# A change to a kernel

A Trainium2 kernel in raw Bass. Each change is traced through the code before it is run; then its result is given, and at the end why.

## The inputs

The reference program's inputs, by name, type and shape:

~~~text
x: float32 [3125, 256]
src: int32 [50000]
dst: int32 [50000]
edge_attr_64: float32 [50000, 64]
edge_weight: float32 [50000]
L0_gnn_W: float32 [256, 256]
L0_gnn_att_src: float32 [8, 32]
L0_gnn_att_dst: float32 [8, 32]
L0_gnn_bias: float32 [256]
L0_gnn_ln_w: float32 [256]
L0_gnn_ln_b: float32 [256]
L0_ffn_router_w: float32 [8, 256]
L0_ffn_w1: float32 [8, 256, 256]
L0_ffn_b1: float32 [8, 256]
L0_ffn_w2: float32 [8, 256, 256]
L0_ffn_b2: float32 [8, 256]
L1_gnn_W1: float32 [256, 576]
L1_gnn_b1: float32 [256]
L1_gnn_W2: float32 [256, 256]
L1_gnn_b2: float32 [256]
L1_gnn_W_ih: float32 [768, 256]
L1_gnn_b_ih: float32 [768]
L1_gnn_W_hh: float32 [768, 256]
L1_gnn_b_hh: float32 [768]
L1_ffn_router_w: float32 [32, 256]
L1_ffn_router_b: float32 [32]
L1_ffn_W1: float32 [32, 256, 64]
L1_ffn_b1: float32 [32, 64]
L1_ffn_W2: float32 [32, 64, 256]
L1_ffn_b2: float32 [32, 256]
L2_gnn_weight: float32 [256, 256]
L2_gnn_bias: float32 [256]
L2_ffn_Wr: float32 [256, 8]
L2_ffn_br: float32 [8]
L2_ffn_W1: float32 [8, 256, 256]
L2_ffn_b1: float32 [8, 256]
L2_ffn_g1: float32 [8, 256]
L2_ffn_be1: float32 [8, 256]
L2_ffn_m1: float32 [8, 256]
L2_ffn_v1: float32 [8, 256]
L2_ffn_W2: float32 [8, 256, 256]
L2_ffn_b2: float32 [8, 256]
L2_ffn_g2: float32 [8, 256]
L2_ffn_be2: float32 [8, 256]
L2_ffn_m2: float32 [8, 256]
L2_ffn_v2: float32 [8, 256]
L2_ffn_Wo: float32 [8, 256, 256]
L2_ffn_bo: float32 [8, 256]
L3_gnn_c1_w1: float32 [256, 256]
L3_gnn_c1_b1: float32 [256]
L3_gnn_c1_w2: float32 [256, 256]
L3_gnn_c1_b2: float32 [256]
L3_gnn_c1_g: float32 [256]
L3_gnn_c1_b: float32 [256]
L3_gnn_bn1_g: float32 [256]
L3_gnn_bn1_b: float32 [256]
L3_gnn_c2_w1: float32 [256, 256]
L3_gnn_c2_b1: float32 [256]
L3_gnn_c2_w2: float32 [256, 256]
L3_gnn_c2_b2: float32 [256]
L3_gnn_c2_g: float32 [256]
L3_gnn_c2_b: float32 [256]
L3_gnn_bn2_g: float32 [256]
L3_gnn_bn2_b: float32 [256]
L3_ffn_gate_w: float32 [256, 16]
L3_ffn_gate_b: float32 [16]
L3_ffn_w1: float32 [16, 256, 512]
L3_ffn_b1: float32 [16, 512]
L3_ffn_w2: float32 [16, 512, 256]
L3_ffn_b2: float32 [16, 256]
L3_ffn_gamma: float32 [256]
L3_ffn_beta: float32 [256]
~~~

## The kernel

This version passes the check below. Parts that the changes do not touch are left out, as marked.

~~~python
from contextlib import ExitStack, contextmanager
import concourse.bass as bass
from concourse import mybir
F32 = mybir.dt.float32
I32 = mybir.dt.int32
BF16 = mybir.dt.bfloat16
ALU = mybir.AluOpType
ACT = mybir.ActivationFunctionType
AX = mybir.AxisListType.X
N, D, E = 3125, 256, 50000
P = 125
NB = N // P
K = D // 128
EC = E // P
NT = (E + NB * 127) // 128 + 1
NT += -NT % 32
SLOTS = NT * 128
G = 8
GROUPS = NT // G
# ... lines 20 to 30 left out
class Chain:
    def __init__(self, eng, sem, base=0):
        self.eng, self.sem, self.base, self.n = eng, sem, base, 0
        self.meanwhile = None
    def step(self, ins):
        ins.then_inc(self.sem, 1)
        self.n += 1
    def sync(self):
        self.eng.wait_ge(self.sem, self.base + self.n)
    def link(self, ins):
        self.step(ins)
        if self.meanwhile:
            self.meanwhile()
        self.sync()
    def loop(self, i, per):
        body = Chain(self.eng, self.sem, self.base + self.n + i * per)
        body.per = per
# ... lines 48 to 59 left out
def phase(nc, name):
    with nc.cleanup_on_exit(), ExitStack() as ctx:
        def sb(what, shape, dt=F32):
            return ctx.enter_context(nc.sbuf_tensor(f"{name}_{what}", shape, dt))
# ... lines 64 to 74 left out
def move_rows(eng, to, from_, sem):
    eng.dma_start(to[SPLIT:P], from_[SPLIT:P]).then_inc(sem, 16)
    eng.dma_start(to[0:SPLIT], from_[0:SPLIT]).then_inc(sem, 16)
LEAD = 5
def move_rows_behind(eng, to, from_, sem, made):
    for t in range(0, NB, LEAD):
        eng.wait_ge(made, t + LEAD)
        move_rows(eng, to[:, t:t + LEAD], from_[:, t:t + LEAD], sem)
# ... lines 83 to 105 left out
EW = 2 + D
PADS = SLOTS - E
PADC = -(-PADS // P)
SC = EC + PADC
SG = 4
# ... lines 111 to 132 left out
def pad_lanes(c):
    return min(P, PADS - c * P)
class Ranking:
    def __init__(self, S, sb, sem, name, bank, addr, blk):
        self.name, self.bank, self.addr, self.blk = name, bank, addr, blk
        self.key = sb(f"{name}_key", [P, EC])
        self.counted, self.based, self.step = sem(f"{name}_counted"), sem(f"{name}_based"), sem(f"{name}_step")
        self.ge = S.acc[:].rearrange("p t c -> p (t c)").bitcast(BF16)[:, 0:(NB + 1) * EC]\
            .rearrange("p (b e) -> p b e", e=EC)
        self.onehot = S.xn[:].rearrange("p t c -> p (t c)").bitcast(BF16)[:, 0:NB * EC]\
            .rearrange("p (b e) -> p b e", e=EC)
        h = (NB + 1) // 2
        first = S.xT[0:P].rearrange("p k n -> p (k n)")[:, 0:h * EC].rearrange("p (b e) -> p b e", e=EC)
        second = S.acc[:].rearrange("p t c -> p (t c)")[:, 0:(NB - h) * EC].rearrange("p (b e) -> p b e", e=EC)
# ... lines 147 to 152 left out
    def dve(self, dve, S, T, meanwhile=None):
        ch = Chain(dve, self.step)
# ... lines 155 to 157 left out
        for b in range(1, NB):
            ch.step(dve.tensor_scalar(ge[:, b, :], self.key[:], float(P * b), None, ALU.is_ge))
# ... lines 160 to 166 left out
        for b0, b1, cum in self.cum:
            ch.step(dve.tensor_copy(T.count[:, b0:b1], cum[:, :, EC - 1]))
# ... lines 169 to 180 left out
        ch.link(dve.tensor_scalar(T.base[:], T.start[0:P], 128.0, -1.0, ALU.mult, ALU.add))
        ch.step(dve.tensor_tensor_scan(T.pads_upto[:], T.one_t[:, 0:NB], T.free[:], 0.0, ALU.mult, ALU.add))
        ch.link(dve.tensor_tensor(T.base[:], T.base[:], S.ps[0:P, self.bank, 32:32 + NB], ALU.add))
        ch.link(dve.tensor_tensor(T.pads_upto[:], T.pads_upto[:], T.free[:], ALU.subtract))
        for b0, b1, cum in self.cum:
            for b in range(b0, b1):
                ch.step(dve.scalar_tensor_tensor(cum[:, b - b0, :], cum[:, b - b0, :], T.base[:, b:b + 1],
# ... lines 188 to 192 left out
        for n, (b0, b1, cum) in enumerate(self.cum):
            ch.step(dve.tensor_reduce(T.pos[:, n, 0:EC], cum.rearrange("p b e -> p e b"), AX, ALU.add))
        ch.step(dve.tensor_reduce(T.pos[:, 0, EC:SC], T.pad_terms[:].rearrange("p b e -> p e b"), AX, ALU.add))
        ch.sync()
        pos = T.pos[:, 0, :]
        ch.step(dve.tensor_tensor(pos[:, 0:EC], pos[:, 0:EC], T.pos[:, 1, 0:EC], ALU.add))
        ch.link(dve.tensor_tensor(pos[:, EC:SC], pos[:, EC:SC], T.pad_no[:], ALU.add))
        ch.link(dve.tensor_copy(T.hi_i[:], pos))
        ch.link(dve.tensor_scalar(T.hi_i[:], T.hi_i[:], 7, None, ALU.arith_shift_right))
# ... lines 202 to 208 stand in the diff
        ch.link(dve.tensor_scalar(self.blk[:], T.iota_t[:], T.start[:, 1:2], None, ALU.is_ge))
        for b in range(2, NB):
            ch.link(dve.scalar_tensor_tensor(self.blk[:], T.iota_t[:], T.start[:, b:b + 1], self.blk[:],
                                             ALU.is_ge, ALU.add))
        ch.link(dve.tensor_copy(S.blk[self.name][:], self.blk[0:1, :]))
class EdgeScatter:
# ... lines 215 to 222 stand in the diff
        self.groups, self.columns = 0, 0
    def load(self, sp, columns):
        view = self.S.edge_rows.rearrange("(p t) w -> p t w", p=P)
        for k in range(self.groups, self.groups + columns // SG):
# ... lines 227 to 233 stand in the diff
            k, m = c // SG, c % SG
            r = k % self.RING
            if m == 0:
                pool.wait_ge(self.loaded[r], ROWS_IN * (k // self.RING + 1))
                pool.sem_inc(self.go, 1)
            pool.indirect_dma_start(
                out=self.S.records["src"],
                out_offset=bass.IndirectOffsetOnAxis(ap=self.addr[:, c:c + 1], axis=0),
                in_=self.stage[:, r, m, :], in_offset=None).then_inc(self.scattered[r], 16)
        self.columns += columns
    def rest(self):
        return EC - self.columns
    def unloaded(self):
# ... lines 247 to 253 stand in the diff
                in_=self.pad[0:n, :], in_offset=None).then_inc(self.pads_out, 16)
        for r in range(self.RING):
            pool.wait_ge(self.scattered[r], 16 * SG * len(range(r, EC // SG, self.RING)))
        pool.wait_ge(self.pads_out, 16 * PADC)
class Tables:
    pass
def front(nc, S, A, scatter, gat):
    place, ntiles = place_vectors()
    S.column = {name: tile * 128 + at for name, (tile, at, _) in place.items()}
    AGROUPS = EC // AG
    node, most = gat.node, gat.most
    with phase(nc, "front") as (sb, sem):
        vec = sb("vec", [128, ntiles, 128])
        turned, loads, jobs, stores = turning(nc, S, A, sb, TURNED)
        vec_zero, consts, pads_set = sem("vec_zero"), sem("consts"), sem("pads_set")
        keys_in, loaded, blocks_turned, blocks_copied, stored = (
            sem(x) for x in ("keys_in", "loaded", "blocks_turned", "blocks_copied", "stored"))
# ... lines 271 to 276 left out
            loads.append((vec[at:at + rows, tile, :], src))
        T = Tables()
        T.one_t, T.ones_p, T.before = sb("one_t", [128, EC]), sb("ones_p", [P, 128]), sb("before", [P, P])
        T.iota_t, T.pad_no = sb("iota_t", [128, NT]), sb("pad_no", [P, PADC])
        T.count, T.total, T.free = sb("count", [P, NB]), sb("total", [128, NB]), sb("free", [128, NB])
        T.tiles_i, T.tiles = sb("tiles_i", [128, NB], I32), sb("tiles", [128, NB])
# ... lines 283 to 294 stand in the diff
            sem(x) for x in ("keys_ready", "staged", "scattered", "back_in", "taken"))
        attr, attr_t = sb("attr", [P, AR, AG, ED]), sb("attr_t", [ED, 2, AG, P])
        ring = sb("edge_ring", [P, ER, AG, EW])
        attr_in = [sem(f"attr_in{r}") for r in range(AR)]
        rows_stored = [sem(f"edge_rows_stored{r}") for r in range(ER)]
        attr_turned, attr_out, edge_product, edge_out = (
# ... lines 301 to 311 left out
        with nc.Block() as block:
            @block.sync
            def _(sp):
                sp.dma_start(key_i[:, 0], A["dst"].rearrange("(p t) -> p t", p=P)).then_inc(keys_in, 16)
                sp.dma_start(key_i[:, 1], A["src"].rearrange("(p t) -> p t", p=P)).then_inc(keys_in, 16)
                sp.dma_start(weight[:], A["edge_weight"].rearrange("(p t) -> p t", p=P)).then_inc(keys_in, 16)
# ... lines 318 to 320 left out
                for g in range(AR):
                    move_rows(sp, attr[:, g], attributes[:, g * AG:(g + 1) * AG, :], attr_in[g])
                move_rows(sp, S.x, A["x"].rearrange("(t p) d -> p t d", p=P), x_in)
# ... lines 324 to 332 left out
                for g in range(AGROUPS):
                    if g + AR < AGROUPS:
                        sp.wait_ge(attr_turned, g + 1)
                        move_rows(sp, attr[:, g % AR], attributes[:, (g + AR) * AG:(g + AR + 1) * AG, :],
                                  attr_in[g % AR])
                    sp.wait_ge(edge_out, 3 * (g + 1))
                    move_rows(sp, out[:, g * AG:(g + 1) * AG, :], ring[:, g % ER], rows_stored[g % ER])
                sp.wait_ge(blocks_copied, len(jobs))
                for to, from_ in stores:
                    sp.dma_start(to, from_).then_inc(stored, 16)
                sp.wait_ge(evacuated, NB)
# ... lines 344 to 350 stand in the diff
                for r in range(ER):
                    sp.wait_ge(rows_stored[r], ROWS_IN * len(range(r, AGROUPS, ER)))
            @block.gpsimd
            def _(pool):
                pool.memset(T.before[:], 1.0).then_inc(consts, 1)
                pool.memset(S.ident[:], 0.0).then_inc(consts, 1)
                pool.memset(S.ident_b[:], 0.0).then_inc(consts, 1)
                pool.iota(T.pad_no[:], pattern=[[P, PADC]], base=0, channel_multiplier=1,
                          allow_small_or_imprecise_dtypes=True).then_inc(consts, 1)
                pool.iota(T.iota_t[:], pattern=[[1, NT]], base=0, channel_multiplier=0,
# ... lines 361 to 367 stand in the diff
                                   base=0, pattern=[[-1, 128]], channel_multiplier=1).then_inc(consts, 1)
                pool.affine_select(out=S.ident_b[:], in_=S.ident_b[:], compare_op=ALU.not_equal, fill=1.0,
                                   base=0, pattern=[[-1, 128]], channel_multiplier=1).then_inc(consts, 1)
                pool.memset(vec[:], 0.0).then_inc(vec_zero, 1)
                pool.memset(pad[:], 0.0).then_inc(pads_set, 1)
                pool.memset(scatter.pad[:], 0.0).then_inc(pads_set, 1)
                pool.wait_ge(pads_set, 2)
                pool.memset(pad[:, 1:2], PAD_KEY).then_inc(pads_set, 1)
                pool.memset(scatter.pad[:, 0:1], PAD_KEY).then_inc(pads_set, 1)
                pool.wait_ge(pads_set, 4)
# ... lines 378 to 391 stand in the diff
                    if j >= 4:
                        pe.wait_ge(blocks_copied, j - 3)
                    pe.transpose(S.ps[0:cols, j % 4, 0:rows], from_, S.ident[0:rows, 0:rows])\
                        .then_inc(blocks_turned, 1)
                src.pe(pe, S, T)
# ... lines 397 to 436 left out
                        ins.then_inc(product, 1)
            @block.scalar
            def _(act):
                for j, (_, to, rows, cols) in enumerate(jobs):
                    act.wait_ge(blocks_turned, j + 1)
# ... lines 442 to 448 stand in the diff
                            act.wait_ge(edge_product, 2 * (g - 1))
                        act.wait_ge(attr_turned, g + 1)
                        act.copy(attr_t[:, g % 2], S.ps[0:ED, g % 2, 0:AG * P].rearrange("c (t e) -> c t e", e=P))\
                           .then_inc(attr_out, 1)
                    if g >= 1:
# ... lines 454 to 457 left out
                        act.copy(ring[:, h % ER, :, 0:2], stage[:, at, 0:2]).then_inc(edge_out, 1)
                        for t in range(0, AG, 2):
                            act.wait_ge(edge_product, 2 * h + t // 2 + 1)
                            act.copy(ring[:, h % ER, t:t + 2, 2:EW],
# ... lines 462 to 470 left out
                        act.wait_ge(product, t + 1)
                        act.copy(S.acc[:, t, 0:D].rearrange("p (c h) -> p h c", h=HEADS),
                                 S.ps[0:P, 3 + t % 3, 0:D].rearrange("p (h c) -> p h c", h=HEADS)).then_inc(evacuated, 1)
            @block.vector
            def _(dve):
# ... lines 476 to 485 stand in the diff
                    keys.link(dve.tensor_copy(stage[:, :, 2], weight[:]))
                dst.dve(dve, S, T, records)
                dve.sem_inc(staged, 1)
                dst.blocks(dve, S, T)
                ln = Chain(dve, ln_step)
# ... lines 491 to 521 left out
                dve.wait_ge(back_in, 16)
                dve.tensor_copy(S.end["dst"][:], back[:, :, 0]).then_inc(taken, 1)
                dve.tensor_copy(S.edge_w[:], back[:, :, 2]).then_inc(taken, 1)
                dve.scalar_tensor_tensor(S.local["dst"][:], dst.blk[:], -float(P), back[:, :, 1],
                                         ALU.mult, ALU.add).then_inc(taken, 1)
                dve.wait_ge(taken, 3)
def layer_norm(nc, S, name, turn=True, early_stats=None, on_sync=None, on_scalar=None):
# ... lines 529 to 574 left out
def inverse_root(ch, dve, S, src, eps, var, root, inv, var_ready, root_ready, n=1):
# ... lines 576 to 583 left out
class Group:
# ... lines 585 to 592 left out
    def since(self, back):
        assert isinstance(self.n, int) or self.least >= back
        return self.least >= back
    def tile_since(self, t, back):
        assert isinstance(self.n, int) or self.least * G + t >= back
        return self.least * G + t >= back
def pipeline(eng, *stages, groups=GROUPS, written_out=False):
    def step(i, g):
        for lag, stage in stages:
            n = U * i + (g - lag)
            if not isinstance(i, int):
                stage(Group(n, (g - lag) % U, i + (g - lag) // U, 2 * U + g - lag))
            elif 0 <= n < groups:
                stage(Group(n, n % U, n // U, n))
# ... lines 607 to 615 left out
def gather_groups(pool, ends, table, rows, free, gathered, go, after=None):
    for n in range(GROUPS):
# ... lines 618 to 620 left out
        for t in range(G):
            pool.indirect_dma_start(
                out=rows[:, n % U, t, :], out_offset=None, in_=table,
                in_offset=bass.IndirectOffsetOnAxis(ap=ends[:, n * G + t:n * G + t + 1], axis=0))\
# ... lines 625 to 629 left out
def one_hots(dve, S, q, onehot, local, selected):
    dve.tensor_tensor(onehot[:, q.slot % onehot.shape[1]], bc_mid(S.iota[:, 0:P], G), bc(local[:, q.tiles()], P),
# ... lines 632 to 634 left out
def accumulate(dve, S, q, ids, width, banks, summed, added, tiles=range(G)):
# ... lines 636 to 642 left out
def turn(pe, S, q, bank, onehot_b, selected, turned, turned_out, banks=2):
# ... lines 644 to 650 left out
def widen(act, S, q, bank, onehot_b, onehot, onehot_t, turned, turned_out, banks=2):
# ... lines 652 to 656 left out
class BlockIds:
    def __init__(self, nc, eng, blk, first=0, count=G):
        self.nc, self.engine, self.blk, self.first, self.count = nc, eng.engine, blk, first, count
    def of(self, q, t):
        if t == 0:
            _, self.values = self.nc.values_load_multi_w_load_instructions(
                self.blk[0:1, bass.ds(q.n * G + self.first, self.count)], engines=[self.engine], min_val=0, max_val=NB - 1,
# ... lines 664 to 676 left out
def gat(nc, S, A, tables, edges):
    ends, local, blk = S.end["dst"], S.local["dst"], S.blk["dst"]
    NEG = -float(2 ** 100)
# ... lines 680 to 682 left out
    with phase(nc, "gat") as (sb, sem):
# ... lines 684 to 686 left out
        ch = Chain(None, dve_step)
# ... lines 688 to 695 left out
        with nc.Block() as block, ExitStack() as ctx:
            def mb(what, shape, dt=F32):
                return ctx.enter_context(nc.sbuf_tensor(f"gat_{what}", shape, dt))
# ... lines 699 to 710 left out
            def _(sp):
# ... lines 712 to 714 left out
                move_rows(sp, own_rows, h_rows[:, 0:NB - 1], own_in)
                move_rows(sp, own_last, h_rows[:, NB - 1], own_in)
                sp.wait_ge(own_in, 2 * ROWS_IN)
            @block.gpsimd
            def _(pool):
                gather_groups(pool, ends, S.rows, rows, summed, gathered, go, lambda: edges.scatter(pool, 6))
            @block.vector
            def _(dve):
                early, late, sums = (BlockIds(nc, dve, blk, *x) for x in ((0, H), (H, H), (0, G)))
# ... lines 724 to 731 left out
                def select(q):
# ... lines 733 to 736 left out
                    one_hots(dve, S, q, onehot_b, local, selected)
                def greatest(half, ids):
                    def stage(q):
# ... lines 740 to 754 left out
                    return stage
# ... lines 756 to 782 left out
                def add_up(tiles):
                    def stage(q):
# ... lines 785 to 799 left out
                    return stage
# ... lines 801 to 804 left out
            def _(act):
                def evacuate(tiles):
                    def stage(q):
# ... lines 808 to 852 left out
            def _(pe):
                ids = BlockIds(nc, pe, blk)
                pe.wait_ge(tables_ready, 1)
                def spread_tile(t):
                    def stage(q):
# ... lines 858 to 872 left out
                def sum_of(t):
                    def stage(q):
# ... lines 875 to 967 left out
def expert_weights(nc, S, A, name, n, rule, weights, bias, comb, comb_t, b2=None, target=None, base=None,
                   picked=None, edges=None, early=None, onto=None, on_sync=None, on_scalar=None):
    with phase(nc, name) as (sb, sem):
# ... lines 971 to 976 left out
        ring = comb_t.shape[1] // P if comb_t is not None else 0
# ... lines 978 to 983 left out
        loaded, product, exp_ready, exp_done, combined, turned, emptied, biased, added = (
            sem(x) for x in ("loaded", "product", "exp_ready", "exp_done", "combined", "turned", "emptied",
                             "biased", "added"))
# ... lines 987 to 991 left out
        with nc.Block() as block:
# ... lines 993 to 1045 left out
            def _(dve):
# ... lines 1047 to 1068 left out
                if rule != "soft":
# ... lines 1070 to 1087 left out
                    ids = bc_mid(S.iota[0:P, 0:n], NB)
# ... lines 1089 to 1096 left out
                if base is not None and not isinstance(base, str):
                    ch.link(dve.tensor_tensor(target, target, base, ALU.add))
                if b2 is not None:
                    for t in range(NB):
# ... lines 1101 to 1104 left out
                        elif base is not None:
# ... lines 1106 to 1111 left out
def experts(nc, S, name, steps, w_first, w_second, w_last, F, act_first, act_second, comb, target,
            masked=None, edges=None, stats=None, b2=None):
    KF = F // 128
    deep = w_second is not None
    BANKS = 2 if (deep or masked is not None) else 4
    with phase(nc, name) as (sb, sem):
# ... lines 1118 to 1121 left out
        consts = sb("consts", [128, 2, len(act_first.tables) + len(act_second.tables if deep else ()), KF])
# ... lines 1123 to 1125 left out
        loaded = [sem(f"weights_loaded{h}") for h in range(2)]
# ... lines 1127 to 1140 left out
        with nc.Block() as block:
            if edges:
                @block.gpsimd
                def _(pool):
                    edges.scatter(pool, edges.rest())
                    edges.finish(pool)
            @block.sync
            def _(sp):
                def biases():
                    move_rows(sp, b2_s.rearrange("p e d -> p (e d)"), row(b2.rearrange("e d -> (e d)")), b2_in)
# ... lines 1151 to 1154 left out
                for e in range(steps if edges else 0):
                    h = e % 2
                    if e >= 2:
                        sp.wait_ge(done[h], e // 2)
                        columns = edges.unloaded() // (steps - e)
                        edges.load(sp, columns - columns % SG if e + 1 < steps else edges.unloaded())
# ... lines 1161 to 1250 left out
            def _(act):
                def layer(i, j, src_sem, out_sem, out, bank0, fn, n0, free_after):
                    h, c = items[j]
                    at, width = cols(c)
                    for f in range(KF):
# ... lines 1256 to 1259 left out
                        mine = [consts[:, h, n0 + n, f:f + 1] for n in range(len(fn.tables))]
# ... lines 1261 to 1269 left out
                def fetch(i, h):
# ... lines 1271 to 1275 left out
                    for n, (table, at) in enumerate(tables):
                        src = table[:, bass.ds(e * KF + at, KF)] if later(i) else table[:, at + e * KF:at + (e + 1) * KF]
                        ins = act.copy(consts[:, h, n, :], src)
# ... lines 1279 to 1293 left out
            def _(dve):
# ... lines 1295 to 1301 left out
                for i in peeled(dve, PER):
                    for j in range(NI + (1 if masked is not None else 0)):
# ... lines 1304 to 1310 left out
                        for t in chunk_blocks(c):
                            m = h * NB + t
                            src, dst = S.ps[0:P, 4 + m % 4, 0:D], target[:, t, 0:D]
# ... lines 1314 to 1317 left out
                            dve.scalar_tensor_tensor(dst, bias, gate, dst, ALU.mult, ALU.add).then_inc(based, 1)
                            dve.wait_ge(last, i * 2 * NB + m + 1)
                            dve.wait_ge(based, i * 2 * NB + m + 1)
                            dve.scalar_tensor_tensor(dst, src, gate, dst, ALU.mult, ALU.add).then_inc(added, 1)
# ... lines 1322 to 1337 left out
def ffn0(nc, S, A, edges):
    with phase(nc, "ffn0") as (sb, sem):
        comb = sb("comb", [P, NB, 8])
        expert_weights(nc, S, A, "route0", 8, "top2", S.turned["L0_ffn_router_w"], None, comb, None,
                       target=S.x[:], base=S.xn[:], edges=edges)
# ... lines 1343 to 1354 left out
def mpnn(nc, S, A):
    ends, local, blk = S.end["src"], S.local["src"], S.blk["src"]
    w1t = S.turned["L1_gnn_W1"]
    with phase(nc, "mpnn") as (sb, sem):
        own = sb("own", [P, NB, 3, D], BF16)
        loaded, product, split, out_own, out_other, stored, back_in, taken = (
            sem(x) for x in ("loaded", "product", "split", "out_own", "out_other", "stored", "back_in", "taken"))
        with nc.Block() as block, ExitStack() as ctx:
            w1 = ctx.enter_context(nc.sbuf_tensor("mpnn_w1", [128, 2, K, D], F32))
            b1 = ctx.enter_context(nc.sbuf_tensor("mpnn_b1", [P, D], F32))
            whole = ctx.enter_context(nc.sbuf_tensor("mpnn_whole", [P, 3, D], F32))
            back = ctx.enter_context(nc.sbuf_tensor("mpnn_back", [128, NT, 2], F32))
            @block.sync
            def _(sp):
                for j in range(2):
# ... lines 1370 to 1376 stand in the diff
                sp.wait_ge(back_in, 16)
                sp.wait_ge(stored, NB // LEAD * ROWS_IN)
            @block.tensor
            def _(pe):
                pe.wait_ge(loaded, 48)
# ... lines 1382 to 1396 left out
            def _(dve):
# ... lines 1398 to 1409 left out
                dve.wait_ge(back_in, 16)
                dve.tensor_copy(ends[:], back[:, :, 1]).then_inc(taken, 1)
                dve.scalar_tensor_tensor(local[:], local[:], -float(P), back[:, :, 0],
# ... lines 1413 to 1418 left out
                             "rectified", "summed", "added", "ready"))
        with nc.Block() as block, ExitStack() as ctx:
            def mb(what, shape, dt=F32):
                return ctx.enter_context(nc.sbuf_tensor(f"mpnn_{what}", shape, dt))
            rows = mb("rows", [128, U, G, D + 1])
# ... lines 1424 to 1430 stand in the diff
                def load(q):
                    for half in range(2):
                        if q.since(1):
                            sp.wait_ge(joined, 2 * q.n - 1 + half)
                        tiles = bass.ds(q.n * G + half * (G // 2), G // 2)
                        sp.dma_start(edge[:, half], view[:, tiles, 2:EW]).then_inc(edges_in[half], 16)
# ... lines 1437 to 1441 left out
            def _(dve):
                ids = BlockIds(nc, dve, blk)
# ... lines 1444 to 1446 left out
                def select(q):
                    if q.since(2):
                        dve.wait_ge(widened, q.n - 1)
                    one_hots(dve, S, q, onehot_b, local, selected)
                def message(t):
                    def stage(q):
# ... lines 1453 to 1458 left out
                    return stage
                def join(half):
                    def stage(q):
# ... lines 1462 to 1467 left out
                    return stage
                pipeline(dve, (0, select), *(
                    stage for half in range(2) for stage in (
# ... lines 1471 to 1493 left out
            def _(pe):
                ids = BlockIds(nc, pe, blk)
# ... lines 1496 to 1503 left out
                def product_of(t):
                    def stage(q):
# ... lines 1506 to 1515 left out
                    return stage
                def sum_of(t):
                    def stage(q):
# ... lines 1519 to 1525 left out
                    return stage
                pe.wait_ge(ready, 2)
                pipeline(pe, (1, turn_one_hots), *(
                    stage for t in range(G) for stage in ((2, product_of(t)), (3, sum_of(t)))))
        gru(nc, S, A)
def gru(nc, S, A):
    with phase(nc, "gru") as (sb, sem):
# ... lines 1533 to 1538 left out
        (loaded, dve_step, turned, turned_out, aggregated, agg_out, gates, gates_out, sig, cand, tanh) = (
            sem(x) for x in ("loaded", "dve_step", "turned", "turned_out", "aggregated", "agg_out", "gates",
                             "gates_out", "sigmoids", "candidates", "tanhs"))
        with nc.Block() as block:
            @block.sync
            def _(sp):
                for dst, n in ((w2, "L1_gnn_W2"), (wi, "L1_gnn_W_ih"), (wh, "L1_gnn_W_hh")):
                    sp.dma_start(dst[:], S.turned[n].rearrange("(k p) f -> p k f", p=128)).then_inc(loaded, 16)
# ... lines 1547 to 1651 left out
def one_expert_each(nc, S, expert_of, node_of, slot_of, w1, b1, w2, weights_in, rows_out):
    T, RR = NODE_TILES, 6
    with phase(nc, "mlp1") as (sb, sem):
# ... lines 1655 to 1668 left out
        with nc.Block() as block:
# ... lines 1670 to 1675 left out
            def _(pool):
                pool.wait_ge(rows_out, ROWS_IN)
                for n in range(T):
                    if n >= RR:
                        pool.wait_ge(turned, n - RR + 1)
                    pool.indirect_dma_start(
                        out=rows[:, n % RR, :], out_offset=None, in_=S.rows_b,
                        in_offset=bass.IndirectOffsetOnAxis(ap=node_of[:, n:n + 1], axis=0))\
# ... lines 1684 to 1686 left out
                for t in range(NB):
                    pool.indirect_dma_start(
                        out=S.acc[:, t, 0:D], out_offset=None, in_=S.slots,
                        in_offset=bass.IndirectOffsetOnAxis(ap=slot_of[:, t:t + 1], axis=0))\
# ... lines 1691 to 1832 left out
def hyperbolic(nc, S, A):
    ends, local, blk = S.end["dst"], S.local["dst"], S.blk["dst"]
    FILL_EVERY = 2
    COEF = 32
    with phase(nc, "hyp") as (sb, sem):
        dve_step, act_ask, act_done = sem("dve_step"), sem("act_ask"), sem("act_done")
        ch = Chain(None, dve_step)
        with ExitStack() as ctx:
# ... lines 1841 to 1875 left out
            with nc.Block() as block, ExitStack() as ctx2:
                def mb(what, shape, dt=F32):
                    return ctx2.enter_context(nc.sbuf_tensor(f"hyp_{what}", shape, dt))
# ... lines 1879 to 1966 left out
                def _(pe):
                    ids = BlockIds(nc, pe, blk)
                    def look_up(tiles):
                        def stage(q):
# ... lines 1971 to 1983 left out
                    def total(tiles):
                        def stage(q):
# ... lines 1986 to 1995 left out
    with phase(nc, "hypn") as (sb, sem):
# ... lines 1997 to 2001 left out
        loaded, u_ready, turned, turned_out, product, emptied, factors, scaled, joined, rectified = (
            sem(x) for x in ("loaded", "u_ready", "turned", "turned_out", "product", "emptied", "factors", "scaled",
                             "joined", "rectified"))
# ... lines 2005 to 2012 left out
        with nc.Block() as block:
# ... lines 2014 to 2019 left out
            def _(dve):
# ... lines 2021 to 2029 left out
                def dot(out, a, b):
                    ch.step(dve.tensor_tensor_reduce(junk[:, made[0] % 4, :], a, b, 1.0, 0.0, ALU.mult, ALU.add, out))
                    made[0] += 1
                    if made[0] >= 4:
                        dve.wait_ge(dve_step, ch.base + ch.n - 3)
# ... lines 2035 to 2258 left out
def hyperconv(nc, S, A, n, hT, weights, loaded):
    ends, local, blk = S.end["dst"], S.local["dst"], S.blk["dst"]
    col = lambda v: S.pcol[:, S.column[f"L3_gnn_{v}"]:S.column[f"L3_gnn_{v}"] + K]
    source = S.xT if n == 1 else hT
    with phase(nc, f"conv{n}") as (sb, sem):
        w1, w2, b1 = weights[n - 1]
        dve_step, product, out, stored = (sem(x) for x in ("dve_step", "product", "out", "stored"))
        ch = Chain(None, dve_step)
# ... lines 2267 to 2292 left out
        with nc.Block() as block, ExitStack() as ctx:
            def mb(what, shape, dt=F32):
                return ctx.enter_context(nc.sbuf_tensor(f"conv{n}_{what}", shape, dt))
# ... lines 2296 to 2336 left out
        with nc.Block() as block, ExitStack() as ctx:
            def mb(what, shape, dt=F32):
                return ctx.enter_context(nc.sbuf_tensor(f"conv{n}_{what}", shape, dt))
# ... lines 2340 to 2421 left out
def hypergraph(nc, S, A, gate_weights):
    with phase(nc, "hgraph") as (sb, sem):
        hT = sb("hT", [128, K, N])
        loaded = sem("loaded")
        weights = [(sb(f"w1_{n}", [128, K, D]), sb(f"w2_{n}", [128, K, D]), sb(f"b1_{n}", [P, D])) for n in (1, 2)]
        def all_weights(sp):
            for n, (w1, w2, b1) in zip((1, 2), weights):
                for dst, v in ((w1, "w1"), (w2, "w2")):
                    sp.dma_start(dst[:], A[f"L3_gnn_c{n}_{v}"].rearrange("(k p) f -> p k f", p=128)).then_inc(loaded, 16)
# ... lines 2431 to 2439 left out
def sort_picks(nc, S, NE, PC, T, C, key, expert_of, node_of, begin, pick_of=None, slot_of=None, scratch=None):
    HALF = NE // 2
    with phase(nc, f"picks{NE}") as (sb, sem):
# ... lines 2443 to 2447 left out
        before, ones_b = sb("before", [P, P], BF16), sb("ones_b", [P, P], BF16)
# ... lines 2449 to 2451 left out
        iota_t, blk = sb("iota_t", [128, T]), sb("blk", [1, T])
        cum, pos = sb("cum", [P, NE, PC]), sb("pos", [P, PC])
        hi_i, hi = sb("hi_i", [P, PC], I32), sb("hi", [P, PC])
        part, col, pad = sb("part", [P, 1]), sb("col", [P, PC]), sb("pad", [128, T])
        number, none, half_i, half = sb("number", [128, T]), sb("none", [128, T]), sb("half_i", [128, T], I32), sb("half", [128, T])
        consts, dve_step, counted, ranks, placed, taken, numbered = (
            sem(x) for x in ("consts", "dve_step", "counted", "ranks", "placed", "taken", "numbered"))
        with nc.Block() as block:
# ... lines 2460 to 2463 left out
            def _(pool):
                pool.memset(before[:], 0.0).then_inc(consts, 1)
                pool.wait_ge(consts, 1)
                pool.affine_select(out=before[:], in_=before[:], compare_op=ALU.is_gt, fill=-1.0, base=0,
                                   pattern=[[1, P]], channel_multiplier=-1).then_inc(consts, 1)
                pool.memset(ones_b[:], 1.0).then_inc(consts, 1)
                pool.iota(iota_t[:], pattern=[[1, T]], base=0, channel_multiplier=0,
                          allow_small_or_imprecise_dtypes=True).then_inc(consts, 1)
                pool.iota(part[:], pattern=[[0, 1]], base=0, channel_multiplier=1,
                          allow_small_or_imprecise_dtypes=True).then_inc(consts, 1)
                pool.iota(col[:], pattern=[[1, PC]], base=1, channel_multiplier=0,
                          allow_small_or_imprecise_dtypes=True).then_inc(consts, 1)
                pool.iota(pad[:], pattern=[[1, T]], base=2 * N + 1, channel_multiplier=T,
                          allow_small_or_imprecise_dtypes=True).then_inc(consts, 1)
            @block.tensor
            def _(pe):
                pe.wait_ge(counted, 1)
                pe.wait_ge(consts, 7)
# ... lines 2482 to 2494 left out
            def _(dve):
# ... lines 2496 to 2527 left out
                dve.wait_ge(consts, 7)
                for g in range(PC // C):
# ... lines 2530 to 2532 left out
                    ch.step(dve.tensor_tensor(at_tile[:, g % 2, :, 0, :], bc_mid(iota_t[0:P], C), bc(hi[:, cols], T),
                                              ALU.is_equal))
                    ch.step(dve.tensor_tensor(at_row[:, g % 2], bc_mid(S.iota[0:P, :], C), bc(pos[:, cols], 128),
# ... lines 2536 to 2543 left out
                ch.link(dve.tensor_reduce(blk[:], begun[:], AX, ALU.add))
                ch.step(dve.tensor_copy(expert_of[:], blk[:]))
                dve.wait_ge(taken, PC // C)
                ch.link(dve.tensor_copy(number[:], S.ps[:, 5, 0:T]))
                ch.link(dve.scalar_tensor_tensor(number[:], number[:], float(PC), S.ps[:, 5, T:2 * T],
# ... lines 2549 to 2551 left out
                else:
                    ch.link(dve.scalar_tensor_tensor(none[:], number[:], 0.0, pad[:], ALU.is_equal, ALU.mult))
# ... lines 2554 to 2556 left out
                    ch.link(dve.tensor_scalar(node_of[:], half[:], float(N - 1), None, ALU.min))
def picked_experts(nc, S, expert_of, node_of, pick_of, w1, w1_in, w2, w2_in, rows_out, finale):
    KF, T, RR, LAG = F3 // 128, PICK_TILES, 6, 4
# ... lines 2560 to 2564 left out
    with phase(nc, "mlp") as (sb, sem):
# ... lines 2566 to 2577 left out
        with nc.Block() as block:
# ... lines 2579 to 2582 left out
            def _(pool):
                pool.wait_ge(rows_out, ROWS_IN)
                for n in range(T + LAG):
                    if n < T:
                        if n >= RR:
                            pool.wait_ge(turned, n - RR + 1)
                        pool.indirect_dma_start(
                            out=rows[:, n % RR, :], out_offset=None, in_=S.rows_b,
                            in_offset=bass.IndirectOffsetOnAxis(ap=node_of[:, n:n + 1], axis=0))\
                            .then_inc(gathered[n % RR], 16)
                    m = n - LAG
                    if m >= 0:
                        pool.wait_ge(evacuated, m + 1)
                        pool.indirect_dma_start(
                            out=S.choices, out_offset=bass.IndirectOffsetOnAxis(ap=pick_of[:, m:m + 1], axis=0),
                            in_=y[:, m % U, :], in_offset=None).then_inc(stored[m % U], 16)
# ... lines 2599 to 2676 left out
def weigh_and_norm(nc, S, pair, gamma, beta, affine, x_in, out):
    C = 5
    CHUNKS = NB // C
    with phase(nc, "final") as (sb, sem):
# ... lines 2681 to 2692 left out
        with nc.Block() as block:
            @block.sync
            def _(sp):
                for c in range(CHUNKS):
                    move_rows(sp, z[:, blocks(c)], choices[:, blocks(c)], z_in[c])
                for c in range(CHUNKS):
                    sp.wait_ge(ended, c + 1)
                    move_rows(sp, rows_out[:, blocks(c), :], S.x[:, blocks(c), :], stored)
# ... lines 2701 to 2770 left out
def ffn3(nc, S, A, out, gates):
    n = NE3
    with phase(nc, "ffn3") as (sb, sem):
# ... lines 2774 to 2776 left out
        expert_of = sb("expert_of", [1, PICK_TILES], I32)
        node_of, pick_of = sb("node_of", [128, PICK_TILES], I32), sb("pick_of", [128, PICK_TILES], I32)
# ... lines 2779 to 2782 left out
        with phase(nc, "second") as (sb2, _):
            w2 = sb2("w2", [128, n, 4, D])
            w1 = S.room[:, 0:n * K * F3].rearrange("p (e k f) -> p e k f", e=n, k=K)
            with phase(nc, "gates") as (sb3, _):
# ... lines 2787 to 2789 left out
                def x_to_memory(act):
                    move_rows(act, rows_x, S.x, x_out)
                def rows_to_memory(act):
                    move_rows(act, S.rows_b.rearrange("(p t) c -> p t c", t=NB), S.xn, rows_out)
# ... lines 2794 to 2803 left out
            def finale(sp, set_aside):
# ... lines 2805 to 2807 left out
                move_rows(sp, S.x, rows_x, x_in)
# ... lines 2809 to 2825 left out
def build(nc, A, out):
    S = Shared()
    with ExitStack() as ctx:
        def sb(name, shape, dt=F32):
            return ctx.enter_context(nc.sbuf_tensor(name, shape, dt))
        def dram(name, shape, dt=F32):
            return nc.dram_tensor(name, shape, dt, kind="Internal").ap()
        S.room = sb("room", [128, 2 * NB * D + K * N])
        S.x = S.room[0:P, 0:NB * D].rearrange("p (t d) -> p t d", d=D)
        S.xn = S.room[0:P, NB * D:2 * NB * D].rearrange("p (t d) -> p t d", d=D)
        S.xT = S.room[:, 2 * NB * D:].rearrange("p (k n) -> p k n", k=K)
        S.acc = sb("acc", [P, NB, XG])
        S.ident, S.iota, S.ident_b = sb("ident", [128, 128]), sb("iota", [128, 128]), sb("ident_b", [128, 128], BF16)
        S.pcol = sb("pcol", [128, place_vectors()[1] * 128])
        S.index = sb("index", [128, 7 * NT])
        index = [S.index[:, i * NT:(i + 1) * NT] for i in range(7)]
        S.end = {"dst": index[0].bitcast(I32), "src": index[1].bitcast(I32)}
        S.local = {"dst": index[2], "src": index[3]}
        S.blk = {"dst": index[4][0:1].bitcast(I32), "src": index[5][0:1].bitcast(I32)}
        S.edge_w = index[6]
# ... lines 2846 to 2852 stand in the diff
        S.choices = dram("choices", (2 * N + PICK_TILES * 128, D))
        S.rows_b = dram("rows_b", (N, D))
        S.slots = dram("slots", (NODE_TILES * 128, D))
        S.rows_c = dram("rows_c", (N, D + 1))
        for step in plan(nc, S, A, out):
            step()
# ... lines 2859 to 2871 left out
~~~

## The check

Each version is built for the chip and then run in the instruction-level simulator with its race detector on. The run must end, and the outputs must be finite and agree with the reference within bounds. A version can fail by a data race, a semaphore race, a deadlock, NaN or inf, wrong values, a read of memory that it has not written, or a refusal by the build. The simulator fills memory that was never written with NaN and refuses most reads of bytes that still belong to an earlier tile. The race detector takes semaphore waits and drains, with what follows from them, as order. Queue order serves between TensorE's matmuls and transposes, except in the row-tile case below; on another engine it does not order a compute instruction's write after an earlier compute instruction's read, whatever the distance. It also counts as data races, when nothing orders them, two engines on one PSUM bank and 32-partition quadrant, reads included; two matmuls from different row tiles of one tiling mode into one bank and quadrant; and two Pool instructions in which different Q7 cores both read or both write the same 16 partitions, the cores being counted from each operand's start partition. A wait on an engine's compute instruction covers its earlier compute instructions. Most reads of SBUF or PSUM bytes last written under another tensor's name are refused, padding included.

## Change 1, to the kernel above

~~~diff
--- before.py
+++ after.py
@@ -202,7 +202,7 @@
         hi = T.pos[:, 1, :]
         ch.link(dve.tensor_copy(hi, T.hi_i[:]))
         ch.link(dve.scalar_tensor_tensor(pos, hi, -128.0, pos, ALU.mult, ALU.add))
-        ch.link(dve.scalar_tensor_tensor(self.addr[:], pos, float(NT), hi, ALU.mult, ALU.add))
+        ch.link(dve.scalar_tensor_tensor(self.addr[0:P], pos, float(NT), hi, ALU.mult, ALU.add))
         self.ch = ch
     def blocks(self, dve, S, T):
         ch = self.ch
@@ -215,8 +215,8 @@
     RING = 3
     def __init__(self, S, A, sb, sem):
         self.S, self.A = S, A
-        self.addr, self.blk = sb("edge_slot", [P, SC], I32), S.local["src"]
-        self.stage, self.pad = sb("edge_stage", [P, self.RING, SG, EW]), sb("edge_pad", [P, EW])
+        self.addr, self.blk = sb("edge_slot", [128, SC], I32), S.local["src"]
+        self.stage, self.pad = sb("edge_stage", [128, self.RING, SG, EW]), sb("edge_pad", [128, EW])
         self.loaded = [sem(f"edge_rows_in{r}") for r in range(self.RING)]
         self.scattered = [sem(f"edge_rows_out{r}") for r in range(self.RING)]
         self.pads_out, self.go = sem("edge_pads_out"), sem("edge_go")
@@ -227,7 +227,7 @@
             r = k % self.RING
             if k >= self.RING:
                 sp.wait_ge(self.scattered[r], 16 * SG * (k // self.RING))
-            move_rows(sp, self.stage[:, r], view[:, k * SG:(k + 1) * SG, :], self.loaded[r])
+            move_rows(sp, self.stage[0:P, r], view[:, k * SG:(k + 1) * SG, :], self.loaded[r])
         self.groups += columns // SG
     def scatter(self, pool, columns):
         for c in range(self.columns, self.columns + columns):
@@ -247,7 +247,7 @@
         return EC - self.groups * SG
     def finish(self, pool):
         for c in range(PADC):
-            n = pad_lanes(c)
+            n = 128 if pad_lanes(c) == P else pad_lanes(c)
             pool.indirect_dma_start(
                 out=self.S.records["src"],
                 out_offset=bass.IndirectOffsetOnAxis(ap=self.addr[0:n, EC + c:EC + c + 1], axis=0),
@@ -283,12 +283,12 @@
         T.upto, T.start, T.base = sb("upto", [128, NB]), sb("start", [128, NB]), sb("base", [P, NB])
         T.pads_upto, T.pad_terms = sb("pads_upto", [128, NB]), sb("pad_terms", [P, NB, PADC])
         T.pos, T.hi_i = sb("pos", [P, 2, SC]), sb("hi_i", [P, SC], I32)
-        dst = Ranking(S, sb, sem, "dst", 7, sb("dst_addr", [P, SC], I32), sb("dst_blk", [128, NT]))
+        dst = Ranking(S, sb, sem, "dst", 7, sb("dst_addr", [128, SC], I32), sb("dst_blk", [128, NT]))
         src = Ranking(S, sb, sem, "src", 6, scatter.addr, scatter.blk)
         h = (NB + 1) // 2
         key_i = S.xT[0:P].rearrange("p k n -> p (k n)").bitcast(I32)[:, h * EC:(h + 2) * EC]\
             .rearrange("p (j e) -> p j e", j=2)
-        weight, pad = sb("weight", [P, EC]), sb("pad", [P, 3])
+        weight, pad = sb("weight", [P, EC]), sb("pad", [128, 3])
         back = sb("back", [128, NT, 3])
         stage = back[0:P, 0:EC, :]
         keys_ready, staged, scattered, back_in, taken = (
@@ -344,7 +344,7 @@
                 sp.wait_ge(scored, 1)
                 move_rows(sp, S.rows.rearrange("(t p) c -> p t c", p=P), S.acc, nodes_stored)
                 sp.wait_ge(scattered, 16 * SC)
-                sp.dma_start(back[:], S.records["dst"].rearrange("(p t) w -> p t w", p=128)).then_inc(back_in, 16)
+                sp.dma_start(back[:], S.records["dst"][0:SLOTS].rearrange("(p t) w -> p t w", p=128)).then_inc(back_in, 16)
                 sp.wait_ge(back_in, 16)
                 sp.wait_ge(nodes_stored, ROWS_IN)
                 sp.wait_ge(stored, 16 * len(stores))
@@ -361,7 +361,9 @@
                           allow_small_or_imprecise_dtypes=True).then_inc(consts, 1)
                 pool.iota(S.iota[:], pattern=[[1, 128]], base=0, channel_multiplier=0,
                           allow_small_or_imprecise_dtypes=True).then_inc(consts, 1)
-                pool.wait_ge(consts, 6)
+                for addr in (dst.addr, scatter.addr):
+                    pool.iota(addr[:], pattern=[[0, SC]], base=SLOTS - P, channel_multiplier=1).then_inc(consts, 1)
+                pool.wait_ge(consts, 8)
                 pool.affine_select(out=T.before[:], in_=T.before[:], compare_op=ALU.is_gt, fill=0.0, base=0,
                                    pattern=[[1, P]], channel_multiplier=-1).then_inc(consts, 1)
                 pool.affine_select(out=S.ident[:], in_=S.ident[:], compare_op=ALU.not_equal, fill=1.0,
@@ -378,14 +380,14 @@
                 pool.wait_ge(staged, 1)
                 pool.sem_inc(scatter.go, 1)
                 for c in range(SC):
-                    n = P if c < EC else pad_lanes(c - EC)
+                    n = 128 if c < EC or pad_lanes(c - EC) == P else pad_lanes(c - EC)
                     pool.indirect_dma_start(
                         out=S.records["dst"],
                         out_offset=bass.IndirectOffsetOnAxis(ap=dst.addr[0:n, c:c + 1], axis=0),
-                        in_=stage[:, c, :] if c < EC else pad[0:n, :], in_offset=None).then_inc(scattered, 16)
+                        in_=back[:, c, :] if c < EC else pad[0:n, :], in_offset=None).then_inc(scattered, 16)
             @block.tensor
             def _(pe):
-                pe.wait_ge(consts, 9)
+                pe.wait_ge(consts, 11)
                 dst.pe(pe, S, T)
                 pe.wait_ge(loaded, 16 * len(loads))
                 for j, (from_, _, rows, cols) in enumerate(jobs):
@@ -442,7 +444,7 @@
                     act.copy(to, S.ps[0:cols, j % 4, 0:rows]).then_inc(blocks_copied, 1)
                 act.wait_ge(var_ready, 1)
                 act.activation(root[:], var[:], ACT.Sqrt).then_inc(root_ready, 1)
-                act.wait_ge(keys_ready, 7)
+                act.wait_ge(keys_ready, 9)
                 for g in range(AGROUPS + 1):
                     if g < AGROUPS:
                         if g >= 2:
@@ -476,10 +478,12 @@
                 keys = Chain(dve, keys_ready)
                 keys.step(dve.memset(T.one_t[:], 1.0))
                 keys.step(dve.memset(T.ones_p[:], 1.0))
+                keys.step(dve.memset(back[96:128, 0:EC, :], 0.0))
+                keys.step(dve.memset(scatter.stage[96:128], 0.0))
                 dve.wait_ge(keys_in, 48)
                 keys.step(dve.tensor_copy(dst.key[:], key_i[:, 0]))
                 keys.link(dve.tensor_copy(src.key[:], key_i[:, 1]))
-                dve.wait_ge(consts, 9)
+                dve.wait_ge(consts, 11)
                 def records():
                     keys.step(dve.tensor_copy(stage[:, :, 0], src.key[:]))
                     keys.step(dve.tensor_copy(stage[:, :, 1], dst.key[:]))
@@ -1370,7 +1374,7 @@
                     sp.dma_start(w1[:, j], w1t[j * D:(j + 1) * D, :].rearrange("(k p) f -> p k f", p=128))\
                       .then_inc(loaded, 16)
                 sp.dma_start(b1[:], row(A["L1_gnn_b1"])).then_inc(loaded, 16)
-                sp.dma_start(back[:], S.records["src"].rearrange("(p t) w -> p t w", p=128)[:, :, 0:2],
+                sp.dma_start(back[:], S.records["src"][0:SLOTS].rearrange("(p t) w -> p t w", p=128)[:, :, 0:2],
                              allow_slow_non_contiguous=True).then_inc(back_in, 16)
                 sp.wait_ge(loaded, 48)
                 move_rows_behind(sp, S.rows_b.rearrange("(t p) c -> p t c", p=P), S.acc[:, :, 0:D], stored, out_other)
@@ -1424,7 +1428,7 @@
             onehot_b, onehot = mb("onehot_b", [128, 2, G, P], BF16), mb("onehot", [128, 2, G, P])
             onehot_t = mb("onehot_t", [P, 2, G, 128], BF16)
             edge = mb("edge", [128, 2, G // 2, D])
-            view = S.records["src"].rearrange("(p t) w -> p t w", p=128)
+            view = S.records["src"][0:SLOTS].rearrange("(p t) w -> p t w", p=128)
             PB = 4
             @block.sync
             def _(sp):
@@ -2846,7 +2850,7 @@
         S.x2 = sb("x2", [P, NB])
         S.ps = ctx.enter_context(nc.psum_tensor("ps", [128, 8, 512], F32))
         S.turned = {n: dram(f"turned_{n}", (c, r)) for n, r, c in TURNED + TURNED_LATER}
-        S.records = {"dst": dram("records_dst", (SLOTS, 3)), "src": dram("records_src", (SLOTS, EW))}
+        S.records = {"dst": dram("records_dst", (SLOTS + 128 - P, 3)), "src": dram("records_src", (SLOTS + 128 - P, EW))}
         S.edge_rows = dram("edge_rows", (E, EW))
         S.rows = dram("rows", (N, XG))
         S.rows_x = dram("rows_x", (N, D))
~~~

### Trace

1. The hunks in order.
- `addr[0:P]` becomes the target of the ranking result.
- `edge_slot`, `edge_stage` and `edge_pad` grow from 125 to 128 partitions.
- `load` writes `stage[0:P, r]`.
- `finish` scatters 128 lanes when `pad_lanes(c) == P`.
- `dst_addr` and `pad` grow to 128 partitions.
- The read back of `records["dst"]` is cut to `[0:SLOTS]`.
- Two Pool iotas fill both `addr` tensors, and the `consts` wait goes from 6 to 8.
- The dst scatter uses 128 lanes from `back[:, c, :]`, and PE waits for `consts` 11.
- ACT waits for `keys_ready` 9.
- DVE gets two memsets on partitions 96 to 127 and waits for `consts` 11.
- Both views of `records["src"]` in mpnn are cut to `[0:SLOTS]`.
- Both record tensors gain 128 - P = 3 rows.

2. Constants. P = 125, NB = 25, EC = 400. NT = 53175 // 128 + 1 = 416, already a multiple of 32. SLOTS = 53248, PADS = 3248, PADC = 26, SC = 426. `pad_lanes(c)` is 125 for c = 0 to 24, and 3248 - 3125 = 123 for c = 25. Thus c = 0 to 24 now use 128 lanes and c = 25 keeps 123.

3. Are the new addresses in bounds? The iota has `base=SLOTS - P` = 53123 and `channel_multiplier=1`, with step 0 over the columns. Partition 125 holds 53248, 126 holds 53249 and 127 holds 53250, in every one of the 426 columns. The tensors have 53251 rows, so the last index is 53250. Bounds close. The reads back stop at row 53247, so no consumer sees the dummy rows, and 53248 still divides by 128.

4. Does the iota race with the ranking's write of `addr[0:P]`? Pool increments `consts` three times for memsets, three for the old iotas, two for the new ones and three for the affine selects: 11. All eight before `pool.wait_ge(consts, 8)` are issued ahead of it. DVE passes `dve.wait_ge(consts, 11)` before `dst.dve(...)`, and the address write comes inside or after that. The count of 11 needs every increment, so it orders both iotas. PE's 11 is reachable too.

5. `keys_ready`: memsets 2 + 2, key copies 2, record copies 3, total 9, which matches `act.wait_ge(keys_ready, 9)`. The chain's own syncs use `n`, so they follow. Could the memset of `back[96:128, 0:EC, :]` overlap with the copies into `stage`, which is `back[0:P]`, on partitions 96 to 124? `keys.link(dve.tensor_copy(src.key[:], ...))` waits for count 6, which includes both memsets, and `records()` runs after it. Closed. A start at partition 96 with 32 partitions stays inside one quadrant.

6. Who writes partitions 125 to 127 before the scatters read them? For dst, the memset of `back`, ahead of `dve.sem_inc(staged, 1)`, and Pool waits for `staged`. The chain sync at 6 makes the memset complete by then. For `pad` and `scatter.pad`, the full memsets and then the column memsets, with `pool.wait_ge(pads_set, 4)`. For `scatter.stage`, the DVE memset in front's block. The stage loads read `edge_rows`, which front itself stores and waits for at its end in `sp.wait_ge(rows_stored[r], ...)`. The visible scatters are in the gat block and later. The place of the first load is in lines left out, but its rows exist only after front's stores. No unwritten byte shows.

7. Does the later read back into `back` collide with the wider scatter source? SP waits for `scattered` at 16 * 426 = 6816 first. The loop issues exactly 426 DMAs, so every one has landed. The ring in `load` waits for `scattered[r]` at 16 * SG * (k // RING), unchanged.

8. Space: the widened SBUF tensors keep their bytes per partition, and a narrow tensor already reserves all 128 partitions. Growth is zero.

9. Are the destination rows still written by one DMA each? In the old version each of the 50000 + 3248 = 53248 lanes has its own slot. In the new dst loop, c = 0 sends partitions 125, 126, 127 to rows 53248, 53249, 53250. c = 1 sends them to the same three rows. So do c = 200, c = 399 and the pads up to c = 424. That makes 425 DMAs with writes to the same 36 bytes of `records_dst`. Within one DMA the three indices differ, so the question is only between DMAs.

10. Does something order them? The loop has only
`in_=back[:, c, :] if c < EC else pad[0:n, :], in_offset=None).then_inc(scattered, 16)`
and no wait from one column to the next. Pool only issues the DMA. The Trainium skill's DMA page says that two DMAs through the same engine or queue are not ordered in their writes, and that the completion semaphore is the ordering available. `scattered` is waited on by SP alone, after all 426. Columns 0 and 1 therefore have two unordered writes of DRAM row 53248.

11. The same holds for `records_src`. In `scatter`, Pool waits for `loaded[r]` once per four columns, so the four scatters with m = 0 to 3 in one group have no wait in `scatter` between them and all write rows 53248 to 53250. A later group in the same ring slot follows the earlier one through `scattered[r]` and the load, but neighbours in other slots do not. The 25 wide pad DMAs in `finish` also have no waits between them.

12. Could the overlap be harmless? In value, yes: nothing reads those rows. The race check, however, names two accesses to DRAM that nothing orders and does not ask whether the bytes are read. It would miss this only if it ignored the actual rows of an indirect write. Counting each scatter as the whole tensor would already have refused the old loop. Printed code elsewhere gives spare entries distinct rows: `pad` in `sort_picks` is an iota with `pattern=[[1, T]]` and `channel_multiplier=T`, and `choices` has `PICK_TILES * 128` spare rows. Here step 0 across columns gives no such separation.

13. Weighing. Bounds, counts, initialisation, alignment and final values all close. The one fault is the shared dummy rows, first met between dst columns 0 and 1 in front, on every schedule since no wait exists. The forecast is a write-write data race on `records_dst`. The remaining doubt is whether the detector follows the runtime addresses of indirect writes; if it does not, the version would pass.

Verdict before the run: it fails with a data race (chance of passing: 30 in 100).

### Result

The version failed with a data race.

~~~text
RaceCondition: Single-core race (core 0)
WRITE(records_dst) without proper synchronization with prior op WRITE(records_dst) that updates front_scattered to 16, but this WRITE only waited on front_scattered >= 0. Both are SDMA packets (numbered per (queue, engine) ring, over the whole run, in the order their producers registered them): prior is packet #0 on SWDGE queue 0 (qPoolDynamic) engine 15; current is packet #1 on SWDGE queue 0 (qPoolDynamic) engine 15: same ring (engine 15), but no packet from #0 up to (not including) #1 carries DMB or WB, and a bit on the later packet itself orders nothing before it. Remedy: DMB or WB on the e [cut]
Prior Instruction I-730 :  PL DMACopy out=[dt.float32@records_dst_set:[[3, 53251], [1, 3]]] in=[dt.float32@front_back_set:[[1248, 128], [1, 3]], dt.int32@front_dst_addr_set:[[426, 128], [1, 1]], R[Pool_last_index_728]] queue=qPoolDynamic mode=Copy oob_is_err=True cce_op=AluOpType.bypass single_packet=False ant_dge_precooked=False  update:S[front_scattered]+=16
Current Instruction I-733 :  PL DMACopy out=[dt.float32@records_dst_set:[[3, 53251], [1, 3]]] in=[dt.float32@front_back_set+3:[[1248, 128], [1, 3]], dt.int32@front_dst_addr_set+1:[[426, 128], [1, 1]], R[Pool_last_index_731]] queue=qPoolDynamic mode=Copy oob_is_err=True cce_op=AluOpType.bypass single_packet=False ant_dge_precooked=False  update:S[front_scattered]+=16
~~~

## Trying a fix

Steps 9 and 10 found it. I-730 and I-733 are dst columns 0 and 1, as `front_dst_addr_set` and `+1` show; their packets #0 and #1 on engine 15 both write rows 53248 to 53250 of `records_dst`. The message is cut at the remedy. Step 11 covers `records_src`.

~~~diff
--- before.py
+++ after.py
@@ -363,5 +363,5 @@
                           allow_small_or_imprecise_dtypes=True).then_inc(consts, 1)
                 for addr in (dst.addr, scatter.addr):
-                    pool.iota(addr[:], pattern=[[0, SC]], base=SLOTS - P, channel_multiplier=1).then_inc(consts, 1)
+                    pool.iota(addr[:], pattern=[[128 - P, SC]], base=SLOTS - P, channel_multiplier=1).then_inc(consts, 1)
                 pool.wait_ge(consts, 8)
                 pool.affine_select(out=T.before[:], in_=T.before[:], compare_op=ALU.is_gt, fill=0.0, base=0,
@@ -2851,5 +2851,6 @@
         S.ps = ctx.enter_context(nc.psum_tensor("ps", [128, 8, 512], F32))
         S.turned = {n: dram(f"turned_{n}", (c, r)) for n, r, c in TURNED + TURNED_LATER}
-        S.records = {"dst": dram("records_dst", (SLOTS + 128 - P, 3)), "src": dram("records_src", (SLOTS + 128 - P, EW))}
+        spare = (128 - P) * SC
+        S.records = {"dst": dram("records_dst", (SLOTS + spare, 3)), "src": dram("records_src", (SLOTS + spare, EW))}
         S.edge_rows = dram("edge_rows", (E, EW))
         S.rows = dram("rows", (N, XG))
~~~

Partition p of column c now starts as 53123 + 3c + p, so lanes 125 to 127 own rows 53248 + 3c to 53250 + 3c. Column 425 would end at 54525, inside 54526 rows. Real lanes keep their slots, so no two scatters share a row. The reads stay cut at `SLOTS`, no count changes and SBUF does not grow. A later fault in left-out uses of the widened tensors remains possible. Chance of passing: 88 in 100.

The patched version passed the check.

The pass confirms that distinct spare rows remove the overlap, for both record tensors together; neither was tested alone, and the patched version was not run on a chip. The patch cures the fault: it adds no wait, keeps the wide scatters and their overlap, and gives up only DRAM, 1278 spare rows per tensor in place of 3. The printed lines show no further place to mend.

## Why change 1 failed

The deciding rule is that one ring does not order a write after an earlier write. The message says so for its pair, and the Trainium skill's page on DMA bandwidth and descriptors agrees. The passing kernel had the same unwaited loop, but its lanes each had a slot of their own.

On a chip (not run) the writes would be unordered too, but every printed read back is cut to `[0:SLOTS]`, so only junk rows are affected and the results would not change.

The trace in hindsight. The forecast was right; steps 9 and 10 decided it. The result settles the doubt of steps 12 and 13: the race, named on a loop that passed while its slots were distinct, shows that the detector follows the runtime rows of an indirect write. Step 6 leaned partly on left-out lines for the place of the first load; the patched version's pass supports its finding. Step 11's second site, `records_src` in `scatter` and `finish`, was not reached by the message. The patched version mends it as well, since its iota serves both address tensors and both record tensors grow.

To carry over. When scatters without waits between them are widened with dummy lanes, check that the dummy indices differ across DMAs as well as within one, even if nothing reads those rows, and that the destination has a row for each.
